# Post-layernorm attention followed by top-one routed low-rank experts

A Trainium2 kernel in Tile, and a series of changes to it. Each change is traced through the code, then its result is given.

The kernel walks 17 × 16 steps over 16 units, each one batch and one group of four heads. `scores` finds each query's negated maximum score one unit ahead, and `weigh` adds it on the tensor engine to the transposed scores, exponentiates them on the scalar engine and sums each partition's share of the denominators on GpSimd. `combine` multiplies by the values and divides, while `after` applies the output projection, both layer norms, the router and the selected expert, placed into later steps by `place` and, for the last batch, into an interleaved tail. Eight PSUM tiles are taken in turn by `bank()`, and SBUF tiles share a few slots per tag. Tile orders every read after its write from the traced accesses, and `keep_order` also ties each engine to program order.

## The reference

~~~python
import numpy as np
import jax
import jax.numpy as jnp
def _softmax(x, axis=-1):
    return jax.nn.softmax(x, axis=axis)
def _gelu(x):
    return jax.nn.gelu(x, approximate=True)
def _silu(x):
    return jax.nn.silu(x)
def _sigmoid(x):
    return jax.nn.sigmoid(x)
def _layernorm(x, axis=-1, eps=1e-05):
    m = jnp.mean(x, axis=axis, keepdims=True)
    v = jnp.var(x, axis=axis, keepdims=True)
    return (x - m) / jnp.sqrt(v + eps)
def _scatter_add(tgt, idx, src, axis=0):
    return tgt.at[idx].add(src)
def _segment_sum(src, seg, n):
    return jax.ops.segment_sum(src, seg, n)
kernel_name = 'mk_seq_postln_d1_jaxref_r4_a7640d'
def setup_inputs(seed: int=0):
    np.random.seed(seed)
    _w = jnp.asarray
    def _L0_attn_setup():
        import jax, jax.numpy as jnp
        import numpy as np
        B, S, D, H = (2, 512, 512, 16)
        HD = D // H
        key = jax.random.key(seed)
        kx, kq, kk, kv, ko = jax.random.split(key, 5)
        scale = 1.0 / np.sqrt(D)
        return {'x': jax.random.normal(kx, (B, S, D), dtype=jnp.float32), 'wq': jax.random.normal(kq, (D, D), dtype=jnp.float32) * scale, 'wk': jax.random.normal(kk, (D, D), dtype=jnp.float32) * scale, 'wv': jax.random.normal(kv, (D, D), dtype=jnp.float32) * scale, 'wo': jax.random.normal(ko, (D, D), dtype=jnp.float32) * scale}
    _L0_attn_in = _L0_attn_setup()
    def _L0_ffn_setup():
        import jax, jax.numpy as jnp
        import numpy as np
        RANK = 64
        SCALING = 1.0 / RANK
        TEMPERATURE = 1.0
        key = jax.random.key(seed)
        k_x, k_a, k_b, k_w = jax.random.split(key, 4)
        B_, S, D = (4, 512, 512)
        E, R, O = (8, RANK, 512)
        x = jax.random.normal(k_x, (B_, S, D), dtype=jnp.float32)
        A = jax.random.normal(k_a, (E, R, D), dtype=jnp.float32) * (1.0 / np.sqrt(D))
        Bw = jax.random.normal(k_b, (E, O, R), dtype=jnp.float32) * 0.02
        Wr = jax.random.normal(k_w, (E, D), dtype=jnp.float32) * (1.0 / np.sqrt(D))
        br = jnp.zeros((E,), dtype=jnp.float32)
        return {'x': x, 'A': A, 'B': Bw, 'Wr': Wr, 'br': br}
    _L0_ffn_in = _L0_ffn_setup()
    _d = {'L0_attn_x': _L0_attn_in['x'], 'L0_attn_wq': _L0_attn_in['wq'], 'L0_attn_wk': _L0_attn_in['wk'], 'L0_attn_wv': _L0_attn_in['wv'], 'L0_attn_wo': _L0_attn_in['wo'], 'L0_ffn_A': _L0_ffn_in['A'], 'L0_ffn_B': _L0_ffn_in['B'], 'L0_ffn_Wr': _L0_ffn_in['Wr'], 'L0_ffn_br': _L0_ffn_in['br']}
    _x0 = _d['L0_attn_x']
    _d['L0_attn_x'] = jax.random.normal(jax.random.fold_in(jax.random.key(seed), 1), (4, 1024, 512), dtype=_x0.dtype)
    del _x0
    return _d
def reference(L0_attn_x, L0_attn_wq, L0_attn_wk, L0_attn_wv, L0_attn_wo, L0_ffn_A, L0_ffn_B, L0_ffn_Wr, L0_ffn_br):
    def _L0_attn_ref(x, wq, wk, wv, wo):
        import jax, jax.numpy as jnp
        import numpy as np
        B, S, D, H = (2, 512, 512, 16)
        HD = D // H
        bsz, seqlen, dim = x.shape
        xq = (x @ wq.T).reshape(bsz, seqlen, H, HD)
        xk = (x @ wk.T).reshape(bsz, seqlen, H, HD)
        xv = (x @ wv.T).reshape(bsz, seqlen, H, HD)
        scores = jnp.einsum('bqhd,bkhd->bhqk', xq, xk)
        probs = jax.nn.softmax(scores.astype(jnp.float32), axis=-1).astype(xq.dtype)
        out = jnp.einsum('bhqk,bkhd->bqhd', probs, xv).reshape(bsz, seqlen, dim)
        return out @ wo.T
    def _L0_ffn_ref(x, A, B, Wr, br):
        import jax, jax.numpy as jnp
        import numpy as np
        RANK = 64
        SCALING = 1.0 / RANK
        TEMPERATURE = 1.0
        batch, seq, d = x.shape
        E, out_dim = (B.shape[0], B.shape[1])
        x_flat = x.reshape(-1, d)
        logits = (x_flat @ Wr.T + br) / TEMPERATURE
        probs = jax.nn.softmax(logits, axis=-1)
        expert_idx = jnp.argmax(probs, axis=-1)
        expert_weight = jnp.max(probs, axis=-1)
        h = jnp.einsum('nd,erd->ner', x_flat, A)
        y = jnp.einsum('ner,eor->neo', h, B) * SCALING
        sel = jnp.take_along_axis(y, expert_idx[:, None, None], axis=1)[:, 0, :]
        out_flat = sel * expert_weight[:, None]
        return out_flat.reshape(batch, seq, out_dim)
    x = L0_attn_x
    x = _layernorm(x + _L0_attn_ref(x, L0_attn_wq, L0_attn_wk, L0_attn_wv, L0_attn_wo), axis=-1)
    x = _layernorm(x + _L0_ffn_ref(x, L0_ffn_A, L0_ffn_B, L0_ffn_Wr, L0_ffn_br), axis=-1)
    return x
_drawn_inputs = setup_inputs
def setup_inputs(seed=0):
    import zlib
    import numpy as np
    out = dict(_drawn_inputs(seed))
    spreads = {'L0_ffn_br': (0.0, 0.8)}
    factors = {'L0_ffn_A': 8.0, 'L0_ffn_B': 8.0, 'L0_ffn_Wr': 8.0}
    for name, (base, spread) in spreads.items():
        noise = np.random.default_rng([zlib.crc32(name.encode()), seed]).standard_normal(out[name].shape)
        drawn = base * np.exp(spread * noise) if base else spread * noise
        out[name] = jnp.asarray(drawn.astype(out[name].dtype))
    for name, factor in factors.items():
        out[name] = (out[name] * factor).astype(out[name].dtype)
    return out
~~~

## The kernel

This version passes the check below.

~~~python
from contextlib import ExitStack
import concourse.bass as bass
import concourse.tile as tile
from concourse import mybir
from concourse.bass import ts
from concourse.masks import make_identity
from concourse._compat import with_exitstack
F32 = mybir.dt.float32
BF16 = mybir.dt.bfloat16
AF = mybir.ActivationFunctionType
ALU = mybir.AluOpType
AX = mybir.AxisListType
PSUM = bass.MemoryType.PSUM
P = 128
HD = 32
GH = P // HD
QC = 256
NP = 3
EPS = 1e-5
def keep_order(tc):
    last = {}
    for i in list(tc.nc.cur_bb.bb.instructions):
        if i.engine in last:
            tc.add_manual_dep(
                i,
                last[i.engine].name,
                mybir.DependencyInfo(mybir.DependencyClass.NoSync, mybir.DependencyReason.DATA),
                reason="program order",
            )
        last[i.engine] = i
@with_exitstack
def attention_then_experts(
    ctx: ExitStack,
    tc: tile.TileContext,
    x: bass.AP,
    xt: bass.AP,
    wq: bass.AP,
    wk: bass.AP,
    wv: bass.AP,
    wo: bass.AP,
    wa: bass.AP,
    wb: bass.AP,
    wr: bass.AP,
    br: bass.AP,
    out: bass.AP,
    rank: int,
):
    nc = tc.nc
    pe, act, dve, pool, sync = nc.tensor, nc.scalar, nc.vector, nc.gpsimd, nc.sync
    B, S, D = x.shape
    E = wr.shape[1]
    C = D // P
    NK = S // P
    NQ = S // QC
    TQ = QC // P
    NS = 2 * NK
    HT = NK // 2
    assert E * rank == D and P % rank == 0 and NS == NQ * NK // 2
    scaling = 1.0 / rank
    const = ctx.enter_context(tc.tile_pool(name="const", bufs=1))
    work = ctx.enter_context(tc.tile_pool(name="work", bufs=2))
    psum = ctx.enter_context(tc.tile_pool(name="psum", bufs=1, space=PSUM))
    banks = [psum.tile([P, 512], F32, tag=f"bank{i}", name=f"bank{i}") for i in range(8)]
    turn_of = [0]
    def bank():
        turn_of[0] += 1
        return banks[(turn_of[0] - 1) % len(banks)]
    def weight(name, src):
        w = const.tile([P, C, src.shape[1]], F32, tag=name, name=name)
        return w, lambda eng: eng.dma_start(w, src.rearrange("(c p) o -> p c o", p=P))
    def load_xt(b, n):
        t = work.tile([P, C, QC], F32, tag="xT", name="xT", bufs=3)
        sync.dma_start(t, xt[b].rearrange("(c p) s -> p c s", p=P)[:, :, ts(n, QC)])
        return t
    wq_sb, load_wq = weight("wq", wq)
    wk_sb, load_wk = weight("wk", wk)
    wv_sb, load_wv = weight("wv", wv)
    wo_sb, load_wo = weight("wo", wo)
    wr_sb, load_wr = weight("wr", wr)
    wa_sb, load_wa = weight("wa", wa)
    wb_sb, load_wb = weight("wb", wb)
    load_wq(sync)
    load_wk(act)
    ident = const.tile([P, P], F32, tag="ident", name="ident")
    make_identity(nc, ident)
    ident_b = const.tile([P, P], BF16, tag="ident_b", name="ident_b")
    pool.tensor_copy(ident_b, ident)
    ones_b = const.tile([P, P], BF16, tag="ones_b", name="ones_b")
    pool.memset(ones_b, 1.0)
    ones = const.tile([P, HD], F32, tag="ones", name="ones")
    pool.memset(ones, 1.0)
    power = const.tile([P, TQ], F32, tag="power", name="power")
    pool.memset(power, -0.5)
    rev = const.tile([P, TQ, E], F32, tag="rev", name="rev")
    for e in range(E):
        pool.memset(rev[:, :, e], float(E - e))
    expand_f = work.tile([NP * E, D], F32, tag="both", name="expand_f")
    pool.memset(expand_f, 0.0)
    for i in range(NP):
        pool.affine_select(
            out=expand_f.rearrange("p (e r) -> p e r", r=rank),
            in_=expand_f.rearrange("p (e r) -> p e r", r=rank),
            compare_op=ALU.not_equal,
            fill=1.0,
            base=-i * E,
            pattern=[[-1, E], [0, rank]],
            channel_multiplier=1,
        )
    expand = const.tile([NP * E, D], BF16, tag="expand", name="expand")
    pool.tensor_copy(expand, expand_f)
    spread_m = [const.tile([P, HT, GH, HD], BF16, tag=f"sm{i}", name=f"sm{i}") for i in range(2)]
    for t in spread_m:
        pool.memset(t, 0.0)
    load_wv(nc.gpsimd)
    load_wo(nc.gpsimd)
    load_wr(nc.gpsimd)
    load_wa(nc.gpsimd)
    load_wb(nc.gpsimd)
    br_sb = const.tile([P, E], F32, tag="br", name="br_sb")
    nc.gpsimd.dma_start(br_sb, br.to_broadcast((P, E)))
    def split(n, parts, name):
        pool.tensor_copy(parts[0], n)
        r = n
        for i in range(1, NP):
            rest = work.tile(list(n.shape), F32, tag=name, name=name, bufs=4)
            pool.tensor_tensor(rest, r, parts[i - 1], ALU.subtract)
            pool.tensor_copy(parts[i], rest)
            r = rest
    units = [(b, g) for b in range(B) for g in range(C)]
    qk, vS, mT, aT, top, probs, dens = {}, {}, {}, {}, {}, {}, {}
    def project_qk(u, n):
        b, g = units[u]
        s = {}
        def load():
            s["x"] = load_xt(b, n)
        def run():
            if n == 0:
                qk[u] = work.tile([P, 2, S], F32, tag="qk", name="qk", bufs=3)
            ps = bank()
            for i, w in enumerate((wq_sb, wk_sb)):
                for c in range(C):
                    pe.matmul(
                        ps[:, ts(i, QC)], w[:, c, ts(g, P)], s["x"][:, c, :], start=(c == 0), stop=(c == C - 1)
                    )
            act.copy(qk[u][:, :, ts(n, QC)], ps.rearrange("p (i q) -> p i q", q=QC))
        return load, run
    def project_v(b, n):
        s = {}
        def load():
            s["x"] = load_xt(b, n)
        def row(t):
            def f():
                if n == 0 and t == 0:
                    vS[b] = [work.tile([P, NK, D // 2], F32, tag="v", name="v", bufs=3) for _ in range(2)]
                ps = bank()
                for c in range(C):
                    pe.matmul(ps, s["x"][:, c, ts(t, P)], wv_sb[:, c, :], start=(c == 0), stop=(c == C - 1))
                for i in range(2):
                    act.copy(vS[b][i][:, n * TQ + t, :], ps[:, ts(i, D // 2)])
            return f
        return [(load if t == 0 else None, row(t)) for t in range(TQ)]
    def scores(u, s):
        t, n = divmod(s, 2)
        if s == 0:
            top[u] = work.tile([P, NK, GH, 2], F32, tag="top", name="top")
        tiles = [bank() for _ in range(GH)]
        for j, ps in enumerate(tiles):
            r = slice(j * HD, (j + 1) * HD)
            pe.matmul(ps, qk[u][r, 0, ts(t, P)], qk[u][r, 1, ts(n, 512)], start=True, stop=True)
        for j, ps in enumerate(tiles):
            dve.tensor_reduce(top[u][:, t, j, n : n + 1], ps, axis=AX.X, op=ALU.max, negate=True)
        if s % (NS // 2) == NS // 2 - 1:
            h = s // (NS // 2)
            m = work.tile([P, HT, GH], F32, tag="m", name="m")
            parts = [spread_m[h][:, :, :, i] for i in range(NP)]
            dve.tensor_reduce(m, top[u][:, ts(h, HT), :, :], axis=AX.X, op=ALU.min)
            split(m, parts, "mrest")
    def turn_m(u, h):
        ps = bank()
        for t in range(HT):
            pe.matmul(
                ps[:, ts(t, P)], spread_m[h][:, t, :, :].rearrange("p j i -> p (j i)"), ident_b, start=True, stop=True
            )
        mT[u, h] = work.tile([P, HT * P], BF16, tag="mT", name="mT", bufs=3)
        act.copy(mT[u, h], ps)
    def weigh(u, s):
        c, kp = divmod(s, NK // 2)
        h, off = divmod(c * QC, HT * P)
        tiles = [bank() for _ in range(GH)]
        rows = [slice(j * HD, (j + 1) * HD) for j in range(GH)]
        for j, ps in enumerate(tiles):
            r = slice(j * HD, j * HD + NP)
            pe.matmul(
                ps.rearrange("p (k q) -> p k q", q=QC),
                ones_b[r, :],
                mT[u, h][r, off : off + QC].unsqueeze(1).to_broadcast((NP, 2, QC)),
                start=True,
                stop=False,
            )
        for k in range(2):
            for r, ps in zip(rows, tiles):
                pe.matmul(
                    ps[:, ts(k, QC)],
                    qk[u][r, 1, ts(2 * kp + k, P)],
                    qk[u][r, 0, ts(c, QC)],
                    start=False,
                    stop=(k == 1),
                )
        pr = work.tile([P, 2, GH, QC], F32, tag="probs", name="probs", bufs=5)
        probs[u, c, kp] = pr
        for j, ps in enumerate(tiles):
            act.activation(pr[:, :, j, :], ps.rearrange("p (k q) -> p k q", q=QC), AF.Exp)
        if kp == 0:
            dens[u, c] = work.tile([P, GH * QC], F32, tag="dens", name="dens")
            pool.tensor_add(
                dens[u, c],
                pr[:, 0].rearrange("p j q -> p (j q)"),
                pr[:, 1].rearrange("p j q -> p (j q)"),
            )
        else:
            for k in range(2):
                pool.tensor_add(dens[u, c], dens[u, c], pr[:, k].rearrange("p j q -> p (j q)"))
    def combine(u, c):
        b, g = units[u]
        ps = bank()
        v = vS[b][g // 2]
        for k in range(NK):
            for j in range(GH):
                col = (g % 2) * P + j * HD
                pe.matmul(
                    ps[j * HD : (j + 1) * HD, 0:QC],
                    v[:, k, col : col + HD],
                    probs[u, c, k // 2][:, k % 2, j, :],
                    start=(k == 0),
                    stop=(k == NK - 1),
                )
        for j in range(GH):
            pe.matmul(
                ps[j * HD : (j + 1) * HD, QC : 2 * QC], ones, dens[u, c][:, ts(j, QC)], start=True, stop=True
            )
        both = work.tile([P, 2 * QC], F32, tag="both", name="both")
        act.copy(both, ps)
        dve.reciprocal(both[:, QC:], both[:, QC:])
        aT[b, g, c] = work.tile([P, QC], F32, tag="aT", name="aT", bufs=17)
        dve.tensor_mul(aT[b, g, c], both[:, :QC], both[:, QC:])
    def after(b, n, late=False):
        s = {"h": {}}
        every = (P, TQ, E)
        def load():
            for t in range(TQ):
                s["h"][t] = work.tile([P, D], F32, tag="h", name="h", bufs=6)
                sync.dma_start(s["h"][t], x[b, ts(n * TQ + t, P), :])
        def stats(t):
            if t == 0:
                s["mv"] = work.tile([P, TQ, 2], F32, tag="mv", name="mv")
            st = work.tile([P, 6], F32, tag="st", name="st")
            dve.bn_stats(st, s["h"][t])
            dve.bn_aggr(s["mv"][:, t, :], st)
            if t == TQ - 1:
                var = work.tile([P, TQ], F32, tag="var", name="var")
                pool.tensor_scalar_add(var, s["mv"][:, :, 1], EPS)
                s["rstd"] = work.tile([P, TQ], F32, tag="rstd", name="rstd")
                pool.tensor_tensor(s["rstd"], var, power, ALU.pow)
        def norm():
            for t in range(TQ):
                dve.tensor_scalar(
                    s["h"][t], s["h"][t], s["mv"][:, t, 0:1], s["rstd"][:, t : t + 1], ALU.subtract, ALU.mult
                )
        def project(t):
            def f():
                ps = bank()
                for c in range(C):
                    pe.matmul(ps, aT[b, c, n][:, ts(t, P)], wo_sb[:, c, :], start=(c == 0), stop=(c == C - 1))
                dve.tensor_add(s["h"][t], ps, s["h"][t])
                stats(t)
            return f
        def turn():
            if late:
                room = work.tile([P, 2, GH, QC], F32, tag="probs", name="room", bufs=5)
                s["hT"], s["u"] = room[:, 0], room[:, 1]
            else:
                s["hT"] = work.tile([P, C, QC], F32, tag="hT", name="hT", bufs=1)
            for t in range(TQ):
                ps = bank()
                for c in range(C):
                    pe.transpose(ps[:, ts(c, P)], s["h"][t][:, ts(c, P)], ident)
                act.copy(s["hT"][:, :, ts(t, P)], ps.rearrange("p (c q) -> p c q", q=P))
        def logits():
            ps = bank()[:, : TQ * E].rearrange("p (t e) -> p t e", e=E)
            for t in range(TQ):
                for c in range(C):
                    pe.matmul(
                        ps[:, t, :], s["hT"][:, c, ts(t, P)], wr_sb[:, c, :], start=(c == 0), stop=(c == C - 1)
                    )
            lg = s["lg"] = work.tile([P, TQ, E], F32, tag="lg", name="lg")
            dve.tensor_add(lg, ps, br_sb.unsqueeze(1).to_broadcast(every))
            best = work.tile([P, TQ], F32, tag="best", name="best")
            dve.tensor_reduce(best, lg, axis=AX.X, op=ALU.max)
            dve.tensor_sub(lg, lg, best.unsqueeze(2).to_broadcast(every))
            s["ex"] = work.tile([P, TQ, E], F32, tag="ex", name="ex")
            act.activation(s["ex"], lg, AF.Exp)
        def gate():
            lg = s["lg"]
            den = work.tile([P, TQ], F32, tag="den", name="den")
            dve.tensor_reduce(den, s["ex"], axis=AX.X, op=ALU.add)
            gt = work.tile([P, TQ], F32, tag="gate", name="gate")
            dve.reciprocal(gt, den)
            dve.tensor_scalar_mul(gt, gt, scaling)
            pick = work.tile([P, TQ, E], F32, tag="pick", name="pick")
            dve.tensor_scalar(pick, lg, 0.0, None, ALU.is_equal)
            dve.tensor_mul(pick, pick, rev)
            first = work.tile([P, TQ], F32, tag="first", name="first")
            dve.tensor_reduce(first, pick, axis=AX.X, op=ALU.max)
            dve.tensor_tensor(pick, pick, first.unsqueeze(2).to_broadcast(every), ALU.is_equal)
            dve.tensor_mul(pick, pick, gt.unsqueeze(2).to_broadcast(every))
            s["g3"] = work.tile([P, TQ, NP, E], BF16, tag="g3", name="g3")
            parts = [s["g3"][:, :, i, :] for i in range(NP)]
            split(pick, parts, "grest")
        def turn_gate():
            ps = bank()
            for t in range(TQ):
                pe.matmul(
                    ps[: NP * E, ts(t, P)],
                    s["g3"][:, t, :, :].rearrange("p i e -> p (i e)"),
                    ident_b,
                    start=True,
                    stop=True,
                )
            s["gT"] = work.tile([NP * E, QC], BF16, tag="gT", name="gT")
            act.copy(s["gT"], ps[: NP * E, :QC])
        def up(k2):
            def f():
                if k2 == 0 and not late:
                    s["u"] = work.tile([P, C, QC], F32, tag="u", name="u", bufs=1)
                u = s["u"][:, ts(k2, 2), :]
                pg, ps = bank(), bank()
                for i in range(2):
                    pe.matmul(pg[:, ts(i, QC)], expand[:, ts(2 * k2 + i, P)], s["gT"], start=True, stop=True)
                act.copy(u, pg.rearrange("p (i q) -> p i q", q=QC))
                for i in range(2):
                    for c in range(C):
                        pe.matmul(
                            ps[:, ts(i, QC)],
                            wa_sb[:, c, ts(2 * k2 + i, P)],
                            s["hT"][:, c, :],
                            start=(c == 0),
                            stop=(c == C - 1),
                        )
                dve.tensor_mul(u, ps.rearrange("p (i q) -> p i q", q=QC), u)
            return f
        def down(t):
            def f():
                ps = bank()
                for k in range(C):
                    pe.matmul(ps, s["u"][:, k, ts(t, P)], wb_sb[:, k, :], start=(k == 0), stop=(k == C - 1))
                dve.tensor_add(s["h"][t], ps, s["h"][t])
                stats(t)
            return f
        def store():
            norm()
            for t in range(TQ):
                sync.dma_start(out[b, ts(n * TQ + t, P), :], s["h"][t])
        first = [project(t) for t in range(TQ)]
        light = [norm, turn, logits, gate, turn_gate]
        second = [up(k) for k in range(C // 2)] + [down(t) for t in range(TQ)]
        return load, first, light, second, store
    steps = [(u, s) for u in range(-1, len(units)) for s in range(NS)]
    fill = {at: [] for at in range(len(steps) + NS)}
    small = {at: [] for at in range(len(steps) + 8 * NS)}
    early = {at: [] for at in range(len(steps) + NS)}
    def at(u, s):
        return (u + 1) * NS + s
    def put(where, load, run):
        fill[where].append(run)
        if load:
            early[max(where - 2, 0)].append(load)
    free = {u: [] for u in range(-1, len(units) + 1)}
    for u in range(-1, len(units)):
        slots = list(range(NS))
        if u >= 0:
            for c in range(NQ):
                where = at(u, (c + 1) * (NS // NQ))
                fill.setdefault(where, []).append(lambda u=u, c=c: combine(u, c))
            slots = [s for s in slots if s % (NS // NQ)]
        if u == -1:
            others = [p for n in range(NQ) for p in project_v(0, n)]
            others += [project_qk(1, n) for n in range(NQ)]
            for i, (load, run) in enumerate(others):
                put(at(-1, (i * NS) // len(others)), load, run)
            continue
        b, g = units[u]
        for n in range(NQ):
            if u + 2 < len(units):
                put(at(u, 4 * n + 1), *project_qk(u + 2, n))
        slots = [s for s in slots if s % 4 != 1]
        if g >= C // 2 and b + 1 < B:
            vs = [p for n in range(NQ) for p in project_v(b + 1, n)]
            mine = vs[(g - C // 2) * NK // 2 : (g - C // 2 + 1) * NK // 2]
            for i, p in enumerate(mine):
                put(at(u, 4 * i + 2), *p)
            slots = [s for s in slots if s % 4 != 2]
        free[u] = slots
    def pipeline(blocks):
        order = list(blocks[0][1])
        for i, blk in enumerate(blocks):
            if i + 1 < len(blocks):
                order += blocks[i + 1][1]
            order += blk[3]
        return order
    def place(blocks, places, delays):
        order = pipeline(blocks)
        seat = {}
        for where, run in zip(places, order):
            fill.setdefault(where, []).append(run)
            seat[id(run)] = where
        before = 0
        for load, first, light, second, store in blocks:
            early.setdefault(max(seat[id(first[0])] - 3, 0), []).append(load)
            w = max(seat[id(first[-1])], before) + 1
            before = seat[id(second[C // 2 - 1])]
            for i, f in enumerate(light):
                small.setdefault(w + delays[i], []).append(f)
            assert w + delays[-1] <= seat[id(second[0])], "too near"
            small.setdefault(seat[id(second[-1])] + 1, []).append(store)
    for b in range(1, B):
        places = [at(u, s) for u in range(b * C, (b + 1) * C) for s in free[u]]
        place([after(b - 1, n) for n in range(NQ)], places, (0, 1, 2, 3, 5))
    for n in range(NQ):
        load, run = project_qk(0, n)
        load()
        run()
    for i, (u, s) in enumerate(steps):
        for f in early.get(i, []):
            f()
        if u >= 0:
            weigh(u, s)
        if u + 1 < len(units):
            scores(u + 1, s)
        for h in range(2):
            if u + 1 < len(units) and s == h * (NS // 2) + NS // 2 - 1:
                small.setdefault(i + 3, []).insert(0, lambda u=u, h=h: turn_m(u + 1, h))
        for f in small.get(i, []):
            f()
        for f in fill.get(i, []):
            f()
    for f in small.get(len(steps), []) + fill.get(len(steps), []):
        f()
    blocks = [after(B - 1, n, late=True) for n in range(NQ)]
    order, loads = [], {0: [0, 1]}
    for n, part in ((0, 1), (1, 1), (2, 1), (0, 3), (1, 3), (3, 1), (2, 3), (3, 3)):
        if (n, part) in ((1, 1), (1, 3)):
            loads[len(order) + part // 2 * 2] = [n + 1 + part // 2]
        order += [(n, f) for f in blocks[n][part]]
    waiting = {}
    for i, (n, f) in enumerate(order):
        for k in loads.get(i, []):
            blocks[k][0]()
        if f is blocks[n][3][0]:
            for g in waiting.pop(n, []):
                g()
        f()
        for k in list(waiting):
            waiting[k].pop(0)()
            if not waiting[k]:
                del waiting[k]
        if f is blocks[n][1][-1]:
            waiting[n] = blocks[n][2][:-1] + [lambda: None, blocks[n][2][-1]]
        if f is blocks[n][3][-1]:
            waiting[n] = [blocks[n][4]]
    for g in sum(waiting.values(), []):
        g()
    keep_order(tc)
def kernel(
    L0_attn_x, L0_attn_wq, L0_attn_wk, L0_attn_wv, L0_attn_wo, L0_ffn_A, L0_ffn_B, L0_ffn_Wr, L0_ffn_br
):
    import numpy as np
    import concourse.bacc as bacc
    from concourse.bass_utils import run_bass_kernel_spmd
    x, A, Bw, br = (np.asarray(a) for a in (L0_attn_x, L0_ffn_A, L0_ffn_B, L0_ffn_br))
    E, R, D = A.shape
    layouts = {
        "x": x,
        "xt": x.transpose(0, 2, 1),
        "wq": np.asarray(L0_attn_wq).T,
        "wk": np.asarray(L0_attn_wk).T,
        "wv": np.asarray(L0_attn_wv).T,
        "wo": np.asarray(L0_attn_wo).T,
        "wa": A.reshape(E * R, D).T,
        "wb": Bw.transpose(0, 2, 1).reshape(E * R, -1),
        "wr": np.asarray(L0_ffn_Wr).T,
        "br": br.reshape(1, E),
    }
    nc = bacc.Bacc("TRN2", target_bir_lowering=False, num_devices=1)
    arrays, args = {}, []
    for name, a in layouts.items():
        a = np.ascontiguousarray(a)
        arrays[f"in_{name}"] = a
        args.append(nc.dram_tensor(f"in_{name}", a.shape, mybir.dt.from_np(a.dtype), kind="ExternalInput").ap())
    args.append(nc.dram_tensor("out_0", x.shape, F32, kind="ExternalOutput").ap())
    with tile.TileContext(nc) as tc:
        attention_then_experts(tc, *args, R)
    r = run_bass_kernel_spmd(nc, [arrays], core_ids=[0])
    return r.results[0]["out_0"]
~~~

## The check

Each version is built for the chip and then run in the instruction-level simulator with its race detector on. The run must end, and the outputs must be finite and agree with the reference within bounds. A version can fail by a data race (a PSUM bank conflict among them), a semaphore race, a deadlock, NaN or inf, wrong values, a read of memory that it has not written, or a refusal by the build. The simulator fills memory that was never written with NaN and refuses most reads of bytes that still belong to an earlier tile. Tile gives a tile its slot at its first write; tiles of one tag take their slots in the order in which the code first writes them, while other ready work may be reordered; a deadlock over slots is found when the kernel is built.

## Change 1, to the kernel above

~~~diff
--- before.py
+++ after.py
@@ -119,12 +119,11 @@
     br_sb = const.tile([P, E], F32, tag="br", name="br_sb")
     nc.gpsimd.dma_start(br_sb, br.to_broadcast((P, E)))
     def split(n, parts, name):
-        pool.tensor_copy(parts[0], n)
         r = n
         for i in range(1, NP):
             rest = work.tile(list(n.shape), F32, tag=name, name=name, bufs=4)
-            pool.tensor_tensor(rest, r, parts[i - 1], ALU.subtract)
-            pool.tensor_copy(parts[i], rest)
+            dve.tensor_tensor(rest, r, parts[i - 1], ALU.subtract)
+            dve.tensor_copy(parts[i], rest)
             r = rest
     units = [(b, g) for b in range(B) for g in range(C)]
     qk, vS, mT, aT, top, probs, dens = {}, {}, {}, {}, {}, {}, {}
@@ -171,9 +170,11 @@
             dve.tensor_reduce(top[u][:, t, j, n : n + 1], ps, axis=AX.X, op=ALU.max, negate=True)
         if s % (NS // 2) == NS // 2 - 1:
             h = s // (NS // 2)
+            a, c = (top[u][:, ts(h, HT), :, i] for i in range(2))
             m = work.tile([P, HT, GH], F32, tag="m", name="m")
             parts = [spread_m[h][:, :, :, i] for i in range(NP)]
-            dve.tensor_reduce(m, top[u][:, ts(h, HT), :, :], axis=AX.X, op=ALU.min)
+            dve.tensor_tensor(m, a, c, ALU.min)
+            dve.tensor_tensor(parts[0], a, c, ALU.min)
             split(m, parts, "mrest")
     def turn_m(u, h):
         ps = bank()
@@ -407,7 +408,7 @@
                 order += blocks[i + 1][1]
             order += blk[3]
         return order
-    def place(blocks, places, delays):
+    def place(blocks, places, gap):
         order = pipeline(blocks)
         seat = {}
         for where, run in zip(places, order):
@@ -419,12 +420,12 @@
             w = max(seat[id(first[-1])], before) + 1
             before = seat[id(second[C // 2 - 1])]
             for i, f in enumerate(light):
-                small.setdefault(w + delays[i], []).append(f)
-            assert w + delays[-1] <= seat[id(second[0])], "too near"
+                small.setdefault(w + i * gap, []).append(f)
+            assert w + (len(light) - 1) * gap <= seat[id(second[0])], "too near"
             small.setdefault(seat[id(second[-1])] + 1, []).append(store)
     for b in range(1, B):
         places = [at(u, s) for u in range(b * C, (b + 1) * C) for s in free[u]]
-        place([after(b - 1, n) for n in range(NQ)], places, (0, 1, 2, 3, 5))
+        place([after(b - 1, n) for n in range(NQ)], places, 1)
     for n in range(NQ):
         load, run = project_qk(0, n)
         load()
@@ -437,8 +438,8 @@
         if u + 1 < len(units):
             scores(u + 1, s)
         for h in range(2):
-            if u + 1 < len(units) and s == h * (NS // 2) + NS // 2 - 1:
-                small.setdefault(i + 3, []).insert(0, lambda u=u, h=h: turn_m(u + 1, h))
+            if u + 1 < len(units) and (s + 0) == h * (NS // 2) + NS // 2 - 1:
+                small.setdefault(i + 1, []).insert(0, lambda u=u, h=h: turn_m(u + 1, h))
         for f in small.get(i, []):
             f()
         for f in fill.get(i, []):
@@ -464,7 +465,7 @@
             if not waiting[k]:
                 del waiting[k]
         if f is blocks[n][1][-1]:
-            waiting[n] = blocks[n][2][:-1] + [lambda: None, blocks[n][2][-1]]
+            waiting[n] = list(blocks[n][2])
         if f is blocks[n][3][-1]:
             waiting[n] = [blocks[n][4]]
     for g in sum(waiting.values(), []):
~~~

The change moves `split` onto the vector engine and drops its copy into `parts[0]`, which `scores` now writes itself, and spaces `turn_m` and the `light` functions more closely. Two things are to be checked: whether every slice of `g3` that `split` and `turn_gate` read has been written in `gate`, and whether `turn_m`, one step after `scores`, reads a complete `spread_m[h]`.

In `gate` the tile `s["g3"]` is made fresh, and `parts` lists its slices `s["g3"][:, :, i, :]` for i = 0, 1, 2. The next line is `split(pick, parts, "grest")`. The loop in `split` runs for i = 1 and 2, and `dve.tensor_copy(parts[i], rest)` writes slices 1 and 2. With `pool.tensor_copy(parts[0], n)` removed, no line writes slice 0 of `g3`. The pass i = 1 nevertheless executes `dve.tensor_tensor(rest, r, parts[i - 1], ALU.subtract)`, which reads slice 0. This subtraction comes before the matmuls of `turn_gate`, so it meets the unwritten bytes first, in the first block that `place` seats.

`spread_m[h]` is written whole by `pool.memset(t, 0.0)`. `scores` fills slice 0 with `dve.tensor_tensor(parts[0], a, c, ALU.min)` before it calls `split`, which fills slices 1 and 2. `turn_m` stands one step later and its matmuls depend on all three writes, so this place holds.

The other caller of `split` was not given the same line: `gate` reads `g3` before anything has written slice 0.

Verdict: it reads memory that it has not written, or goes out of bounds.

Result: the version read memory that it had not written, or went out of bounds.

~~~text
RuntimeError: Attempt to read data for sbuf tensor g3_3550 (id: 262) accessed memory that's uninitialized
~~~

## Change 2, to the kernel above

~~~diff
--- before.py
+++ after.py
@@ -464,12 +464,11 @@
             if not waiting[k]:
                 del waiting[k]
         if f is blocks[n][1][-1]:
-            waiting[n] = blocks[n][2][:-1] + [lambda: None, blocks[n][2][-1]]
+            waiting[n] = list(blocks[n][2])
         if f is blocks[n][3][-1]:
             waiting[n] = [blocks[n][4]]
     for g in sum(waiting.values(), []):
         g()
-    keep_order(tc)
 def kernel(
     L0_attn_x, L0_attn_wq, L0_attn_wk, L0_attn_wv, L0_attn_wo, L0_ffn_A, L0_ffn_B, L0_ffn_Wr, L0_ffn_br
 ):
~~~

The change removes the call to `keep_order` and the idle turn that stood before the last function of `light` in the tail. Two things are to be checked: whether slots of shared tags such as `probs` and the eight `banks` can still be granted without a circular wait once ready work may be reordered, and whether `turn_gate` still reads `g3` and `gT` only after their writers.

`banks` holds eight tiles made once under eight tags, so `bank()` asks for no slot; a bank's next writer waits only for accesses earlier in the code. `weigh` makes one `probs` tile a step and `combine(u, c)` stands at step 4(c + 1), behind that step's `weigh`: five tiles for five slots. The tail adds four `room` tiles after the last `combine`. `hT` has one slot, and block 1's `turn` falls at relative step 13, after block 0's `up(1)` at 11. `h` peaks at three blocks of two tiles for six slots, `aT` at 16 of 17. First writes of one tag keep code order, so every wait points to earlier code, and the earliest unfinished instruction can always proceed. No circle forms.

In the tail each turn of `waiting` runs one function per block, `gate` before `turn_gate`. Without the idle turn, block 1's `turn_gate` moves from position 9 to 8, behind its `gate` at 7. `split` writes all three slices of `g3`, the matmuls depend on them, and `up` depends on `act.copy(s["gT"], ps[: NP * E, :QC])`. The reads stay behind their writers.

Verdict: it passes the check.

Result: the version passed the check.

## Change 3, on top of change 2

~~~diff
--- before.py
+++ after.py
@@ -17,17 +17,14 @@
 QC = 256
 NP = 3
 EPS = 1e-5
-def keep_order(tc):
-    last = {}
-    for i in list(tc.nc.cur_bb.bb.instructions):
-        if i.engine in last:
-            tc.add_manual_dep(
-                i,
-                last[i.engine].name,
-                mybir.DependencyInfo(mybir.DependencyClass.NoSync, mybir.DependencyReason.DATA),
-                reason="program order",
-            )
-        last[i.engine] = i
+class InOrder:
+    def __init__(self, tc, engine):
+        self.tc, self.engine = tc, engine
+    def __getattr__(self, name):
+        build = getattr(self.engine, name)
+        def call(*args, **kwargs):
+            return self.tc.keep_in_program_order(build(*args, **kwargs))
+        return call
 @with_exitstack
 def attention_then_experts(
     ctx: ExitStack,
@@ -46,7 +43,7 @@
     rank: int,
 ):
     nc = tc.nc
-    pe, act, dve, pool, sync = nc.tensor, nc.scalar, nc.vector, nc.gpsimd, nc.sync
+    pe, act, dve, pool, sync = (InOrder(tc, e) for e in (nc.tensor, nc.scalar, nc.vector, nc.gpsimd, nc.sync))
     B, S, D = x.shape
     E = wr.shape[1]
     C = D // P
@@ -119,12 +116,11 @@
     br_sb = const.tile([P, E], F32, tag="br", name="br_sb")
     nc.gpsimd.dma_start(br_sb, br.to_broadcast((P, E)))
     def split(n, parts, name):
-        pool.tensor_copy(parts[0], n)
         r = n
         for i in range(1, NP):
             rest = work.tile(list(n.shape), F32, tag=name, name=name, bufs=4)
-            pool.tensor_tensor(rest, r, parts[i - 1], ALU.subtract)
-            pool.tensor_copy(parts[i], rest)
+            dve.tensor_tensor(rest, r, parts[i - 1], ALU.subtract)
+            dve.tensor_copy(parts[i], rest)
             r = rest
     units = [(b, g) for b in range(B) for g in range(C)]
     qk, vS, mT, aT, top, probs, dens = {}, {}, {}, {}, {}, {}, {}
@@ -171,9 +167,11 @@
             dve.tensor_reduce(top[u][:, t, j, n : n + 1], ps, axis=AX.X, op=ALU.max, negate=True)
         if s % (NS // 2) == NS // 2 - 1:
             h = s // (NS // 2)
+            a, c = (top[u][:, ts(h, HT), :, i] for i in range(2))
             m = work.tile([P, HT, GH], F32, tag="m", name="m")
             parts = [spread_m[h][:, :, :, i] for i in range(NP)]
-            dve.tensor_reduce(m, top[u][:, ts(h, HT), :, :], axis=AX.X, op=ALU.min)
+            dve.tensor_tensor(m, a, c, ALU.min)
+            dve.tensor_tensor(parts[0], a, c, ALU.min)
             split(m, parts, "mrest")
     def turn_m(u, h):
         ps = bank()
@@ -315,6 +313,7 @@
             dve.tensor_mul(pick, pick, gt.unsqueeze(2).to_broadcast(every))
             s["g3"] = work.tile([P, TQ, NP, E], BF16, tag="g3", name="g3")
             parts = [s["g3"][:, :, i, :] for i in range(NP)]
+            dve.tensor_copy(parts[0], pick)
             split(pick, parts, "grest")
         def turn_gate():
             ps = bank()
@@ -407,7 +406,7 @@
                 order += blocks[i + 1][1]
             order += blk[3]
         return order
-    def place(blocks, places, delays):
+    def place(blocks, places, gap):
         order = pipeline(blocks)
         seat = {}
         for where, run in zip(places, order):
@@ -419,12 +418,12 @@
             w = max(seat[id(first[-1])], before) + 1
             before = seat[id(second[C // 2 - 1])]
             for i, f in enumerate(light):
-                small.setdefault(w + delays[i], []).append(f)
-            assert w + delays[-1] <= seat[id(second[0])], "too near"
+                small.setdefault(w + i * gap, []).append(f)
+            assert w + (len(light) - 1) * gap <= seat[id(second[0])], "too near"
             small.setdefault(seat[id(second[-1])] + 1, []).append(store)
     for b in range(1, B):
         places = [at(u, s) for u in range(b * C, (b + 1) * C) for s in free[u]]
-        place([after(b - 1, n) for n in range(NQ)], places, (0, 1, 2, 3, 5))
+        place([after(b - 1, n) for n in range(NQ)], places, 1)
     for n in range(NQ):
         load, run = project_qk(0, n)
         load()
@@ -437,8 +436,8 @@
         if u + 1 < len(units):
             scores(u + 1, s)
         for h in range(2):
-            if u + 1 < len(units) and s == h * (NS // 2) + NS // 2 - 1:
-                small.setdefault(i + 3, []).insert(0, lambda u=u, h=h: turn_m(u + 1, h))
+            if u + 1 < len(units) and (s + 0) == h * (NS // 2) + NS // 2 - 1:
+                small.setdefault(i + 1, []).insert(0, lambda u=u, h=h: turn_m(u + 1, h))
         for f in small.get(i, []):
             f()
         for f in fill.get(i, []):
~~~

The change orders instructions as they are built through `InOrder`, moves `split` onto the vector engine with `parts[0]` written by its callers, and brings `turn_m` and `turn_gate` forward. Two things are to be checked: whether both callers of `split` fill `parts[0]` before it is subtracted, and whether the fixed order on each engine lets every tile slot be released before its next first write.

`split` reads `parts[0]` in its pass i = 1. `scores` executes `dve.tensor_tensor(parts[0], a, c, ALU.min)` before the call, and `gate` executes `dve.tensor_copy(parts[0], pick)` before its call. Passes 1 and 2 then write the other two slices, so both callers hand over defined bytes and all three pieces exist.

`InOrder` ties an instruction to earlier code on its engine, as data dependencies do, so the order is safe if code order never needs more slots than a tag has. `turn_m` for half 0 stands at step 8 and for half 1 at step 0 of the next unit; `weigh` reads half 1 from step 8, so two of three `mT` slots are live. In a batch, block 0's `light` falls at steps 4 to 8 and its `up` calls at 10 and 11; `before` sets block 1's `turn` to 13, after the single `hT` slot is free. `u` runs 10 to 15, then 22 to 27. In the tail the last block's load is at position 12, after block 0's `store` at 10 frees two of six `h` slots. Every slot wait therefore points backwards and is met.

Verdict: it passes the check.

Result: the version passed the check.

## Change 4, on top of change 3

~~~diff
--- before.py
+++ after.py
@@ -91,7 +91,7 @@
     rev = const.tile([P, TQ, E], F32, tag="rev", name="rev")
     for e in range(E):
         pool.memset(rev[:, :, e], float(E - e))
-    expand_f = work.tile([NP * E, D], F32, tag="both", name="expand_f")
+    expand_f = const.tile([NP * E, D], F32, tag="expand_f", name="expand_f")
     pool.memset(expand_f, 0.0)
     for i in range(NP):
         pool.affine_select(
@@ -238,11 +238,12 @@
             )
         both = work.tile([P, 2 * QC], F32, tag="both", name="both")
         act.copy(both, ps)
-        dve.reciprocal(both[:, QC:], both[:, QC:])
-        aT[b, g, c] = work.tile([P, QC], F32, tag="aT", name="aT", bufs=17)
-        dve.tensor_mul(aT[b, g, c], both[:, :QC], both[:, QC:])
-    def after(b, n, late=False):
-        s = {"h": {}}
+        rec = work.tile([P, QC], F32, tag="rec", name="rec")
+        dve.reciprocal(rec, both[:, QC:])
+        aT[b, g, c] = work.tile([P, QC], F32, tag="aT", name="aT", bufs=18)
+        dve.tensor_mul(aT[b, g, c], both[:, :QC], rec)
+    def after(b, n):
+        s = {"h": {}, "ps": {}}
         every = (P, TQ, E)
         def load():
             for t in range(TQ):
@@ -273,11 +274,7 @@
                 stats(t)
             return f
         def turn():
-            if late:
-                room = work.tile([P, 2, GH, QC], F32, tag="probs", name="room", bufs=5)
-                s["hT"], s["u"] = room[:, 0], room[:, 1]
-            else:
-                s["hT"] = work.tile([P, C, QC], F32, tag="hT", name="hT", bufs=1)
+            s["hT"] = work.tile([P, C, QC], F32, tag="hT", name="hT", bufs=1)
             for t in range(TQ):
                 ps = bank()
                 for c in range(C):
@@ -329,7 +326,7 @@
             act.copy(s["gT"], ps[: NP * E, :QC])
         def up(k2):
             def f():
-                if k2 == 0 and not late:
+                if k2 == 0:
                     s["u"] = work.tile([P, C, QC], F32, tag="u", name="u", bufs=1)
                 u = s["u"][:, ts(k2, 2), :]
                 pg, ps = bank(), bank()
@@ -442,13 +439,13 @@
             f()
         for f in fill.get(i, []):
             f()
-    for f in small.get(len(steps), []) + fill.get(len(steps), []):
+    for f in fill.get(len(steps), []):
         f()
-    blocks = [after(B - 1, n, late=True) for n in range(NQ)]
+    blocks = [after(B - 1, n) for n in range(NQ)]
     order, loads = [], {0: [0, 1]}
     for n, part in ((0, 1), (1, 1), (2, 1), (0, 3), (1, 3), (3, 1), (2, 3), (3, 3)):
-        if (n, part) in ((1, 1), (1, 3)):
-            loads[len(order) + part // 2 * 2] = [n + 1 + part // 2]
+        if part == 1 and n + 1 < NQ and n > 0:
+            loads.setdefault(len(order), []).append(n + 1)
         order += [(n, f) for f in blocks[n][part]]
     waiting = {}
     for i, (n, f) in enumerate(order):
~~~

The change gives `expand_f` and the reciprocal their own tiles, adds an `aT` buffer, drops the `late` variant and reschedules the tail loads. Two things are to be checked: whether each `hT`, `u` and `h` slot in the interleaved tail is released by work not queued behind its next first write, and whether the enlarged `const` and `work` pools fit in a partition of SBUF.

In the tail `turn` of block 1 runs after position 5 of `order`, while block 0's `up` calls, which read the `hT` tile, stand at 6 and 7; `hT` has `bufs=1`. The loads of block 3 move to position 4, when blocks 0 to 2 hold all six `h` slots, and the first `store` on `sync` comes at position 10. Both waits point to work queued behind them, a fault for the scheduler; `u` is used one block at a time.

The scheduler runs only when `with tile.TileContext(nc) as tc` is left, while the pools' sizes follow from the `tile` calls alone. The Trainium skill, "SBUF — State Buffer", gives about 208 KiB usable per partition. `const` holds 48 KiB of large weights, 4.375 KiB of other constants and now 2 KiB of `expand_f`: 54.375. `work` holds `probs` 40, `qk` 24, `v` 24, `aT` 18, `xT` 12, `h` 12, `dens` 8, `hT` and `u` 8, `both` 4, `mT` 3 and `rec` 2: 155 KiB before the small tags. The sum of 209.375 KiB exceeds the partition, so `work` finds no room and the build stops there first.

Verdict: the build refuses it.

Result: the version was refused by the build.

~~~text
ValueError: Not enough space for pool "work" with 158.1875 kb per partition, max_allocated=0 in MemoryType.SB. There was 153.46875 kb per partition left
  Pool allocated at kernel.py:58
  line 496, in kernel: attention_then_experts(tc, *args, R)
~~~

## Change 5, on top of change 3

~~~diff
--- before.py
+++ after.py
@@ -167,11 +167,9 @@
             dve.tensor_reduce(top[u][:, t, j, n : n + 1], ps, axis=AX.X, op=ALU.max, negate=True)
         if s % (NS // 2) == NS // 2 - 1:
             h = s // (NS // 2)
-            a, c = (top[u][:, ts(h, HT), :, i] for i in range(2))
             m = work.tile([P, HT, GH], F32, tag="m", name="m")
             parts = [spread_m[h][:, :, :, i] for i in range(NP)]
-            dve.tensor_tensor(m, a, c, ALU.min)
-            dve.tensor_tensor(parts[0], a, c, ALU.min)
+            dve.tensor_reduce(m, top[u][:, ts(h, HT), :, :], axis=AX.X, op=ALU.min)
             split(m, parts, "mrest")
     def turn_m(u, h):
         ps = bank()
~~~

The change computes `m` in `scores` with one `tensor_reduce` again and no longer writes `parts[0]` of `spread_m[h]` there. Two things are to be checked: whether `spread_m[h][:, :, :, 0]` holds a defined value whenever `split` and `turn_m` read it, and whether the shift reaching `weigh` through `mT` is common to a query's numerator and denominator and keeps `Exp` in range.

`pool.memset(t, 0.0)` writes each `spread_m` tile whole, and no line now writes slice 0 afterwards. `split` writes slices 1 and 2, so slice 0 is a defined zero at every read. The pass i = 1 computes `rest` as m − 0 and stores m rounded to bf16 in slice 1; the pass i = 2 stores the rounded remainder in slice 2. Each rounding to nearest leaves at most 2^-8 of its input, so the pieces sum to m within 2^-16 of it. `turn_m` stands a step later and depends on these writes.

`m` is the minimum of two negated maxima, the negated largest score over 1024 keys. `weigh` multiplies `ones_b` by the NP rows of `mT`, which adds one number to all 128 key rows of a query's column, and the same number for every `kp`. After `AF.Exp` that shift is one factor in every probability. `combine` sums the same tiles into numerator and, through `dens`, denominator, and `dve.reciprocal` with `dve.tensor_mul` cancels the factor. Exponents stay at or near zero and below, so `Exp` neither overflows nor leaves an empty denominator.

Verdict: it passes the check.

Result: the version passed the check.

## Change 6, on top of change 3

~~~diff
--- before.py
+++ after.py
@@ -116,11 +116,12 @@
     br_sb = const.tile([P, E], F32, tag="br", name="br_sb")
     nc.gpsimd.dma_start(br_sb, br.to_broadcast((P, E)))
     def split(n, parts, name):
+        pool.tensor_copy(parts[0], n)
         r = n
         for i in range(1, NP):
             rest = work.tile(list(n.shape), F32, tag=name, name=name, bufs=4)
-            dve.tensor_tensor(rest, r, parts[i - 1], ALU.subtract)
-            dve.tensor_copy(parts[i], rest)
+            pool.tensor_tensor(rest, r, parts[i - 1], ALU.subtract)
+            pool.tensor_copy(parts[i], rest)
             r = rest
     units = [(b, g) for b in range(B) for g in range(C)]
     qk, vS, mT, aT, top, probs, dens = {}, {}, {}, {}, {}, {}, {}
~~~

The change moves the subtractions and copies of `split` to `pool` and restores its copy into `parts[0]`, while its callers keep their own writes of that slice. Two things are to be checked: whether the two writes of `parts[0]` are ordered and leave the same value, and whether `pool`, in program order with the `dens` additions, finishes `split` for `turn_m` and `turn_gate` without a circular wait.

`scores` writes slice 0 on `dve` with `dve.tensor_tensor(parts[0], a, c, ALU.min)`, and `gate` with `dve.tensor_copy(parts[0], pick)`. `split` then executes `pool.tensor_copy(parts[0], n)` on the same bytes, so the traced write-after-write dependency puts the pool copy second. Its source is `m`, the same minimum in float32, or `pick` itself, so the same number is rounded. The subtraction that follows on `pool` reads what that copy left, and the three pieces still sum to the input. All operands lie in SBUF, as the Trainium skill's "GPSIMD Engine Reference" demands of this engine.

On `pool` the `split` of step i stands behind that step's `dens` additions, which wait for `AF.Exp` of step i, which waits for the matmuls of `weigh` in step i. `turn_m` is at step i + 1 and `turn_gate` one step after `gate`, so each stands on the tensor engine behind the matmuls its pieces depend on. `dens` needs two slots: `combine(u, c)` frees one at step 4(c + 1), before the next first write at step 4(c + 2). `mrest` and `grest` take two of four slots per call. Every wait points to earlier code.

Verdict: it passes the check.

Result: the version passed the check.

## Change 7, on top of change 3

~~~diff
--- before.py
+++ after.py
@@ -412,14 +412,12 @@
         for where, run in zip(places, order):
             fill.setdefault(where, []).append(run)
             seat[id(run)] = where
-        before = 0
         for load, first, light, second, store in blocks:
             early.setdefault(max(seat[id(first[0])] - 3, 0), []).append(load)
-            w = max(seat[id(first[-1])], before) + 1
-            before = seat[id(second[C // 2 - 1])]
+            w = seat[id(first[-1])]
             for i, f in enumerate(light):
-                small.setdefault(w + i * gap, []).append(f)
-            assert w + (len(light) - 1) * gap <= seat[id(second[0])], "too near"
+                small.setdefault(w + 1 + i * gap, []).append(f)
+            assert w + 1 + (len(light) - 1) * gap < seat[id(second[0])], "too near"
             small.setdefault(seat[id(second[-1])] + 1, []).append(store)
     for b in range(1, B):
         places = [at(u, s) for u in range(b * C, (b + 1) * C) for s in free[u]]
~~~

The change drops `before` from `place`, so each block's `light` functions are placed from its own last `first` step alone, and rewrites the assertion accordingly. Two things are to be checked: whether `turn` first writes the single `hT` slot only after the previous block's `up` calls in code order, and whether each block's `turn_gate` still precedes its first `up` under the new assertion.

Counted from the first step of unit 4, `places` begins 2, 3, 6, 7, 10, 11. Block 0's `first` sits at 2 and 3, block 1's at 6 and 7, block 0's `up` calls at 10 and 11. Block 1 now has w = 7, so its `norm` falls at 8 and its `turn` at 9. The tag `hT` has `bufs=1`, and block 0's tile is read until `up(1)` at 11.

At step 9 the first `act.copy` into block 1's `hT` waits for that slot, and `act` keeps program order, so all its later work waits too. The tensor engine fills two banks in `turn`, one in `project_qk` at step 9 and four in `weigh` at step 10: seven banks that only `act` empties. `scores` takes the eighth, and its second matmul needs the first of the seven, whose copy is blocked. `pe`, also in order, never reaches `up(0)`, so `hT` is never released and the circle closes.

The assertion compares 8 with 10 and 12 with 22, so each `turn_gate` does precede its own `up`; it never compares `turn` with the previous block.

Verdict: it deadlocks.

Result: the version deadlocked.

~~~text
DeadlockException: Deadlock detected!
Tile hT_3677 (needed by I-3682, InstTensorCopy from kernel.py::26) is waiting for a slot of tag 'hT' (without tag= or offset=, a tile's tag is its name) of pool 'work' (bufs=1); all of that tag's slots are held by hT_3429.
If the tiles on a line above must be live at the same time, raise bufs= for their tag or give some of them another tag.
  line 496, in kernel: with tile.TileContext(nc) as tc:
~~~

## Change 8, on top of change 3

~~~diff
--- before.py
+++ after.py
@@ -17,14 +17,17 @@
 QC = 256
 NP = 3
 EPS = 1e-5
-class InOrder:
-    def __init__(self, tc, engine):
-        self.tc, self.engine = tc, engine
-    def __getattr__(self, name):
-        build = getattr(self.engine, name)
-        def call(*args, **kwargs):
-            return self.tc.keep_in_program_order(build(*args, **kwargs))
-        return call
+def keep_order(tc):
+    last = {}
+    for i in list(tc.nc.cur_bb.bb.instructions):
+        if i.engine in last:
+            tc.add_manual_dep(
+                i,
+                last[i.engine].name,
+                mybir.DependencyInfo(mybir.DependencyClass.NoSync, mybir.DependencyReason.DATA),
+                reason="program order",
+            )
+        last[i.engine] = i
 @with_exitstack
 def attention_then_experts(
     ctx: ExitStack,
@@ -43,7 +46,7 @@
     rank: int,
 ):
     nc = tc.nc
-    pe, act, dve, pool, sync = (InOrder(tc, e) for e in (nc.tensor, nc.scalar, nc.vector, nc.gpsimd, nc.sync))
+    pe, act, dve, pool, sync = nc.tensor, nc.scalar, nc.vector, nc.gpsimd, nc.sync
     B, S, D = x.shape
     E = wr.shape[1]
     C = D // P
@@ -468,6 +471,7 @@
             waiting[n] = [blocks[n][4]]
     for g in sum(waiting.values(), []):
         g()
+    keep_order(tc)
 def kernel(
     L0_attn_x, L0_attn_wq, L0_attn_wk, L0_attn_wv, L0_attn_wo, L0_ffn_A, L0_ffn_B, L0_ffn_Wr, L0_ffn_br
 ):
~~~

The change replaces the `InOrder` wrapper with plain engines and one `keep_order` call after everything has been traced. Two things are to be checked: whether `cur_bb.bb.instructions` lists every instruction in code order, so that the added edges form no cycle with the data dependencies, and whether that order, now also covering `make_identity` and the `nc.gpsimd` loads, lets every tile slot be granted.

The kernel's loops are Python loops and no runtime branch or loop opens another block, so `tc.nc.cur_bb.bb.instructions` holds the instructions in the order in which they were traced. `keep_order` is the last line of `attention_then_experts`, before the `TileContext` is left and scheduling starts, so it sees all of them. Each added edge goes from an instruction to the preceding one with the same `i.engine`. Data dependencies also go from later to earlier code, so the two kinds of edge cannot form a cycle.

`make_identity` and the `nc.gpsimd` loads write `const` tiles, each under its own tag and never reused, so the pool engine's prologue waits for no slot there. `expand_f` takes one of two `both` slots and is last read by `pool.tensor_copy(expand, expand_f)` in the prologue. Afterwards code order stays within the slots: five `probs` tiles when `combine` runs, six `h` tiles for three blocks, two `dens`, three `qk`, and one `hT`, whose next `turn` at relative step 13 follows `up(1)` at 11. Each slot wait is for earlier code, so the fixed order can be granted.

Verdict: it passes the check.

Result: the version passed the check.
